# A change to a kernel

A Trainium2 kernel in raw Bass. Each change is traced through the code before it is run; then its result is given, and at the end why.

## The inputs

From the reference program:

~~~python
kernel_name = 'mk_macaron_d1_jaxref_r8_8198d4'
~~~

The reference program's inputs, by name, type and shape:

~~~text
L0_attn_x: float32 [2, 1024, 256]
L0_attn_Wq: float32 [256, 256]
L0_attn_bq: float32 [256]
L0_attn_Wk: float32 [256, 64]
L0_attn_bk: float32 [64]
L0_attn_Wv: float32 [256, 64]
L0_attn_bv: float32 [64]
L0_attn_Wo: float32 [256, 256]
L0_attn_bo: float32 [256]
L0_ffn_w_gate: float32 [256, 1024]
L0_ffn_w_up: float32 [256, 1024]
L0_ffn_w_down: float32 [1024, 256]
~~~

## The kernel

This version passes the check below. Parts that the changes do not touch are left out, as marked.

~~~python
import concourse.bass as bass
from concourse import mybir
from contextlib import ExitStack
F32 = mybir.dt.float32
F32R = mybir.dt.float32r
BF16 = mybir.dt.bfloat16
ALU = mybir.AluOpType
ACT = mybir.ActivationFunctionType
P = 128
EPS = 1e-5
ROPE_BASE = 10000.0
MASKED = -1.0e30
class Steps:
    def __init__(self, sem, per_round):
        self.sem, self.per_round, self.n = sem, per_round, 0
# ... lines 16 to 28 left out
class NormedChunks:
    def __init__(self, nc, ctx, tag, x, ident, N):
        _, self.TILES, self.C = x.shape
        self.x, self.ident, self.N = x, ident, N
        self.TPC = N // P
        self.KT = self.C // P
        TPC, C, KT = self.TPC, self.C, self.KT
        def sb(name, shape, dt):
            return ctx.enter_context(nc.sbuf_tensor(f"{tag}_{name}", shape, dt))
        def sem(name):
            return ctx.enter_context(nc.semaphore(f"{tag}_{name}"))
# ... lines 40 to 55 left out
        self.hi_ready = sem("xt_hi_ready")
        self.lo_ready = sem("xt_lo_ready")
# ... lines 58 to 79 left out
    def transpose(self, pe, c):
        pe.wait_ge(self.xn_ready, c + 1)
        for t in range(self.TPC):
            for k in range(self.KT):
                last = pe.transpose(self.xt_ps[:, k, t * P:(t + 1) * P], self.xn[:, t, k * P:(k + 1) * P],
                                    self.ident[:])
        last.then_inc(self.xt_done, 1)
# ... lines 87 to 96 left out
def ffn_phase(nc, tag, x, weights, ident, weights_ready, x_ready, out_rows):
    _, TILES, C = x.shape
    KT = C // P
    wg, wu, wd = weights
    BLKS = wd[0].shape[1]
    J = 4
    N = 512
    TPC = N // P
    CHUNKS = TILES // TPC
    assert BLKS == 2 and CHUNKS >= 3
    with ExitStack() as ctx:
        def sb(name, shape, dt):
            return ctx.enter_context(nc.sbuf_tensor(f"{tag}_{name}", shape, dt))
        def pb(name, shape, dt=F32):
            return ctx.enter_context(nc.psum_tensor(f"{tag}_{name}", shape, dt))
        def sem(name):
            return ctx.enter_context(nc.semaphore(f"{tag}_{name}"))
# ... lines 114 to 135 left out
        hi_ready = sem("hi_ready")
        lo_ready = sem("lo_ready")
        hs_free = sem("hs_free")
        y_done = sem("y_done")
        y_added = sem("y_added")
        stored = sem("stored")
        block = ctx.enter_context(nc.Block())
# ... lines 143 to 221 left out
        def _(dve):
            step = Steps(dve_step, per_round=BLKS * 10)
# ... lines 224 to 247 left out
            def add_down(c):
                dve.wait_ge(y_done, c + 1)
                rows = x[:, bass.ds(c * TPC, TPC), :].rearrange("p t c -> p (t c)")
# ... lines 251 to 277 left out
        def _(pool):
            def low_parts(c, blk):
                pool.wait_ge(hs_free, c * BLKS + blk + 1)
                for j in range(J):
                    pool.wait_ge(hi_ready, (c * BLKS + blk) * J + j + 1)
                    pool.tensor_tensor(hs_lo[:, blk, j, :], hs[:, j, :], hs_hi[:, blk, j, :].bitcast(F32),
                                       ALU.subtract).then_inc(lo_ready, 1)
            normed.exponents(pool)
            normed.inverse_deviation(pool, 0)
            with pool.Fori(0, CHUNKS - 1) as c:
                normed.inverse_deviation(pool, c + 1)
                low_parts(c, 0)
                low_parts(c, 1)
            low_parts(CHUNKS - 1, 0)
            low_parts(CHUNKS - 1, 1)
        @block.sync
        def _(sp):
            if out_rows is not None:
                with sp.Fori(0, CHUNKS) as c:
                    sp.wait_ge(y_added, c + 1)
                    sp.dma_start(out_rows[:, bass.ds(c * TPC, TPC), :],
                                 x[:, bass.ds(c * TPC, TPC), :]).then_inc(stored, 16)
                sp.wait_ge(stored, CHUNKS * 16)
            else:
                sp.wait_ge(y_added, CHUNKS)
def qkv_phase(nc, x, ident, wqkv, bias_cols, bv_row, cos_t, sin_t, q_rows, k_rows, v):
    w_hi, w_lo = wqkv
    N = 512
    B_T = x.shape[1] * P
    CHUNKS = B_T // N
    QM = 2
    UNITS = QM + 1
    _, KVH, _, HD = v.shape
    KV = KVH * HD
    with ExitStack() as ctx:
        def sb(name, shape, dt):
            return ctx.enter_context(nc.sbuf_tensor(f"qkv_{name}", shape, dt))
        def pb(name, shape, dt=F32):
            return ctx.enter_context(nc.psum_tensor(f"qkv_{name}", shape, dt))
        def sem(name):
            return ctx.enter_context(nc.semaphore(f"qkv_{name}"))
        normed = NormedChunks(nc, ctx, "qkv", x, ident, N)
        TPC, KT = normed.TPC, normed.KT
        biases = sb("biases", [P, 2 * UNITS], F32)
        bv = sb("bv", [P, KV], F32)
# ... lines 323 to 328 left out
        parts = sb("parts", [P, UNITS, 3, N], BF16)
# ... lines 330 to 335 left out
        turned_ready = sem("turned_ready")
        hi_ready = sem("hi_ready")
        rest_ready = sem("rest_ready")
        mid_ready = sem("mid_ready")
# ... lines 340 to 346 stand in the diff
            def units(c, first=False):
                normed.wait_split(pe, c)
                for u in range(UNITS):
                    if not (first and u < 2):
# ... lines 351 to 360 left out
            def values(c):
                pe.wait_ge(v_ready, c)
                col = 2 * UNITS * P
                for t in range(TPC):
                    rows = slice(t * P, (t + 1) * P)
# ... lines 366 to 378 left out
                values(c)
        @block.scalar
        def _(act):
            def part(c, u, i):
# ... lines 383 to 389 stand in the diff
                    act.activation(parts[:, u, 1, :], rest[:, u, :], ACT.Copy).then_inc(mid_ready, 1)
            with act.Fori(0, CHUNKS) as c:
                normed.high_parts(act, c)
                for u, i in ((0, 0), (1, 0), (0, 1), (2, 0), (1, 1), (2, 1)):
                    part(c, u, i)
        @block.vector
        def _(dve):
            def turn(c, u):
                n = c * UNITS + u
                dve.wait_ge(qk_done, n + 1)
                tokens = bass.ds(c * N, N)
                dve.scalar_tensor_tensor(out=by_cos[:, u, :], in0=qk_ps[u % 2][0][:], scalar=biases[:, 2 * u:2 * u + 1],
                                         in1=cos[:, tokens], op0=ALU.add, op1=ALU.mult)
                dve.scalar_tensor_tensor(out=by_sin[:, u, :], in0=qk_ps[u % 2][1][:],
                                         scalar=biases[:, 2 * u + 1:2 * u + 2], in1=sin[:, tokens],
                                         op0=ALU.add, op1=ALU.mult).then_inc(by_ready, 1)
            def lo_part(c, u):
                dve.wait_ge(mid_ready, c * UNITS + u + 1)
                dve.tensor_tensor(parts[:, u, 2, :], rest[:, u, :], parts[:, u, 1, :], ALU.subtract).then_inc(lo_ready, 1)
# ... lines 409 to 435 left out
        def _(pool):
            def add_turned(c, u):
                pool.wait_ge(by_ready, c * UNITS + u + 1)
                pool.tensor_tensor(turned[:, u, :], by_cos[:, u, :], by_sin[:, u, :], ALU.add).then_inc(turned_ready, 1)
            def leave_rest(c, u):
                pool.wait_ge(hi_ready, c * UNITS + u + 1)
                pool.tensor_tensor(rest[:, u, :], turned[:, u, :], parts[:, u, 0, :], ALU.subtract).then_inc(rest_ready, 1)
# ... lines 443 to 455 left out
            chunk(CHUNKS - 1, last=True)
        @block.sync
        def _(sp):
            sp.dma_start(biases[:], bias_cols).then_inc(tables_loaded, 16)
# ... lines 460 to 481 stand in the diff
    HEADS = q_rows.shape[0] // HD
    KVH = k_rows.shape[0] // HD
    B = q_rows.shape[2] // T
    GROUPS = B * KVH
    QPK = HEADS // KVH
    KB = T // P
# ... lines 488 to 496 stand in the diff
    CHUNK_FIRST = [[q for q, _, _ in S_UNITS].index(qc) for qc in range(QC)]
    CHUNK_LAST = [first - 1 for first in CHUNK_FIRST[1:]] + [SU - 1]
    M_UNITS = [(t, h, kc, min(N, (t + 1) * P - kc * N)) for t in range(KB) for kc in range(t // TPC + 1)
# ... lines 500 to 522 stand in the diff
        def pb(name, shape, dt=F32):
# ... lines 524 to 550 stand in the diff
        bo_loaded = sem("bo_loaded")
        v_staged = sem("v_staged")
        m_done = sem("m_done")
        m_taken = sem("m_taken")
        max_step = sem("max_step")
        shift_ready = sem("shift_ready")
        t_done = sem("t_done")
        shift_t_ready = sem("shift_t_ready")
        s_done = sem("s_done")
        exp_done = sem("exp_done")
# ... lines 561 to 566 stand in the diff
        def after(r, e):
            return (r, 1) if e == 0 else (r + 1, 0)
# ... lines 569 to 606 stand in the diff
                qc, kb, q0 = S_UNITS[u]
                n = g * SU + u
                if u == 0:
                    pe.wait_ge(v_staged, g + 1)
                if u in CHUNK_FIRST:
                    pe.wait_ge(o_taken, QC * g + qc)
                pe.wait_ge(exp_done, 2 * n + 2)
# ... lines 614 to 667 stand in the diff
                g = 2 * r + e
                step.n = (3 + 4) * e + 3 * qc
                dve.wait_ge(m_taken, g * MU + (MU if qc else MU_HALF))
                top = max_a[:, :, qc * TPC:(qc + 1) * TPC].rearrange("p h t -> p t h")
                if qc:
                    step.mark(dve.tensor_tensor(max_ab[:], top, max_b[:].rearrange("p h t -> p t h"), ALU.max))
                    dve.wait_ge(max_step, step.value(r))
                    top = max_ab[:]
                step.mark(dve.tensor_scalar(shift[qc][:, :, :, 0], top, -1.0, None, ALU.mult))
                dve.wait_ge(max_step, step.value(r))
                step.mark(dve.scalar_tensor_tensor(out=left[:], in0=top, scalar=-1.0, in1=shift[qc][:, :, :, 0],
                                                   op0=ALU.mult, op1=ALU.subtract))
                dve.wait_ge(max_step, step.value(r))
                step.mark(dve.tensor_copy(shift[qc][:, :, :, 1], left[:]))
                dve.wait_ge(max_step, step.value(r))
                dve.tensor_tensor(shift[qc][:, :, :, 2], left[:], shift[qc][:, :, :, 1], ALU.subtract)\
                   .then_inc(shift_ready, 1)
            def group(r, e):
                for m in range(MU):
                    m_unit(r, e, m)
# ... lines 688 to 693 stand in the diff
                group(r, 1)
        @block.scalar
        def _(act):
            def exponentials(r, e, u):
                g = 2 * r + e
                n = g * SU + u
                _, _, q0 = S_UNITS[u]
# ... lines 701 to 732 stand in the diff
            group(ROUNDS - 1, 0)
            group(ROUNDS - 1, 1, last=True)
        @block.gpsimd
        def _(pool):
            def mask(r, e, u):
# ... lines 738 to 744 stand in the diff
                g = 2 * r + e
                pool.tensor_copy(vs[e][:, :, 0:HD], v.rearrange("p h (b k) d -> p (h b k) d", b=B)
                                 [:, bass.ds(g * KB, KB), :]).then_inc(v_staged, 1)
            def add_bias(r, e):
                tile = x[:, bass.ds(2 * r + e, 1), :].rearrange("p a c -> p (a c)")
# ... lines 750 to 756 stand in the diff
                    if u == DIAGONAL[TPC - 1]:
                        add_bias(r, e)
            pool.memset(causal[:], 0.0).then_inc(masks_ready, 1)
            pool.wait_ge(masks_ready, 1)
            pool.affine_select(out=causal[:, N - P:], in_=causal[:, N - P:], compare_op=ALU.is_ge, fill=MASKED, base=0,
                               pattern=[[-1, P]], channel_multiplier=1).then_inc(masks_ready, 1)
            for e in range(2):
                pool.memset(sk[e][:], 1.0).then_inc(ones_ready, 1)
            for e in range(2):
                pool.memset(vs[e][:], 0.0).then_inc(ones_ready, 1)
            pool.wait_ge(ones_ready, 4)
            for e in range(2):
                pool.memset(vs[e][:, :, HD:HD + 1], 1.0).then_inc(ones_ready, 1)
# ... lines 770 to 772 left out
            with pool.Fori(0, ROUNDS - 1) as r:
                group(r, 0)
                group(r, 1)
            group(ROUNDS - 1, 0)
# ... lines 777 to 835 stand in the diff
        def pb(name, shape):
            return [ctx.enter_context(nc.psum_tensor(f"out_{name}{e}", shape, F32)) for e in range(2)]
        def sem(name):
            return ctx.enter_context(nc.semaphore(f"out_{name}"))
        sums = sb("sums", [P, KVH, P], F32)
        inverse = sb("inverse", [P, KVH * HPK, 1], F32)
        attn = sb("attn", [P, KVH * HPK, HD], F32)
        at_hi = sb("at_hi", [P, KT, P], F32R)
        at_lo = sb("at_lo", [P, KT, P], F32R)
# ... lines 845 to 851 stand in the diff
        at_done = sem("at_done")
        hi_ready = sem("hi_ready")
        lo_ready = sem("lo_ready")
        y_done = sem("y_done")
        y_added = sem("y_added")
        block = ctx.enter_context(nc.Block())
        ROUNDS = TILES // 2
# ... lines 859 to 902 stand in the diff
                        last = pe.matmul(y_ps[e][:], hs[:, k, :], ws[:, k, :], start=(i == 0), stop=(i == 3 * KT - 1))
                        i += 1
                last.then_inc(y_done, 1)
# ... lines 906 to 937 stand in the diff
        loaded = [ctx.enter_context(nc.semaphore(f"raw_loaded{n}")) for n in range(len(splits))]
        hi_done = ctx.enter_context(nc.semaphore("w_hi_done"))
        lo_done = ctx.enter_context(nc.semaphore("w_lo_done"))
        block = ctx.enter_context(nc.Block())
        pieces = [(n, read(raw), hi, lo) for n, (raw, (_, _, ps)) in enumerate(zip(raws, splits)) for read, hi, lo in ps]
        @block.sync
        def _(sp):
            sp.dma_start(x[:], x_rows).then_inc(x_loaded, 16)
            for raw, (rows, _, _), sem in zip(raws, splits, loaded):
                sp.dma_start(raw[:], rows).then_inc(sem, 16)
        @block.gpsimd
        def _(pool):
            make_identity(pool, ident, ident_ready)
            pool.wait_ge(ident_ready, 2)
            pool.tensor_copy(ident_bf[:], ident[:]).then_inc(ident_ready, 1)
        @block.scalar
        def _(act):
            for n, src, hi, _ in pieces:
                act.wait_ge(loaded[n], 16)
                act.activation(hi, src, ACT.Copy).then_inc(hi_done, 1)
        @block.vector
        def _(dve):
            for i, (n, src, hi, lo) in enumerate(pieces):
                dve.wait_ge(hi_done, i + 1)
                dve.tensor_tensor(lo, src, hi.bitcast(F32), ALU.subtract).then_inc(lo_done, 1)
# ... lines 963 to 969 stand in the diff
    KT, BLKS, J = C // P, HID // 512, 4
    KV = bv.shape[0]
    KVH = KV // HD
    with ExitStack() as ctx:
        def sb(name, shape, dt, on=ctx):
            return on.enter_context(nc.sbuf_tensor(name, shape, dt))
        def sem(name):
            return ctx.enter_context(nc.semaphore(name))
        x = sb("x", [P, TILES, C], F32)
        ident = sb("ident", [P, P], F32)
        ident_bf = sb("ident_bf", [P, P], BF16)
        parts = ("hi", "lo")
# ... lines 982 to 993 stand in the diff
                     w[0][:, k, b], w[1][:, k, b]) for b in range(BLKS) for k in range(KT)]
        def whole(w):
            return [(lambda raw: raw[:], w[0][:], w[1][:])]
        splits = [(w_gate.rearrange("(k p) n -> p k n", p=P), [P, KT, HID], by_blocks(wg)),
                  (w_up.rearrange("(k p) n -> p k n", p=P), [P, KT, HID], by_blocks(wu)),
                  (w_down.rearrange("(b p j) c -> p b j c", p=P, j=J), [P, BLKS, J, C], whole(wd)),
                  (w_qkv.rearrange("(k p) n -> p k n", p=P), [P, KT, w_qkv.shape[1]], whole(wqkv)),
# ... lines 1001 to 1012 stand in the diff
    inverse = (1.0 / np.float32(ROPE_BASE) ** (np.arange(0, HD, 2, dtype=np.float32) / np.float32(HD))).astype(np.float32)
    angles = np.outer(np.arange(T, dtype=np.float32), inverse).astype(np.float32)
    cos = np.repeat(np.cos(angles), 2, axis=1).T
# ... lines 1016 to 1020 left out
def kernel(**inputs):
# ... lines 1022 to 1026 left out
    B, T, C = x.shape
    HD = 8
    wq, wk, bq, bk = a["attn_Wq"], a["attn_Wk"], a["attn_bq"], a["attn_bk"]
    tiles = [wq[:, :P], wq[:, P:], np.concatenate([wk, wk], axis=1)]
    w_qkv = np.concatenate([w for t in tiles for w in (t, swapped(t))] + [a["attn_Wv"]], axis=1)
    b_tiles = [bq[:P], bq[P:], np.concatenate([bk, bk])]
    bias_cols = np.stack([b for t in b_tiles for b in (t, swapped(t))], axis=1)
    cos_t, sin_t = rope_tables(T, B, HD)
# ... lines 1035 to 1044 left out
~~~

## The check

Each version is built for the chip and then run in the instruction-level simulator with its race detector on. The run must end, and the outputs must be finite and agree with the reference within bounds. A version can fail by a data race, a semaphore race, a deadlock, NaN or inf, wrong values, a read of memory that it has not written, or a refusal by the build. The simulator fills memory that was never written with NaN and refuses most reads of bytes that still belong to an earlier tile.

## Change 1, to the kernel above

~~~diff
--- before.py
+++ after.py
@@ -340,7 +340,7 @@
         lo_ready = sem("lo_ready")
         v_ready = sem("v_ready")
         stored = [sem(f"stored{u}") for u in range(UNITS)]
-        Q_DMAS, K_DMAS = 3, 4
+        PARTS = 3
         block = ctx.enter_context(nc.Block())
         @block.tensor
         def _(pe):
@@ -383,7 +383,7 @@
                 n = c * UNITS + u
                 if i == 0:
                     act.wait_ge(turned_ready, n + 1)
-                    act.wait_ge(stored[u], 16 * (Q_DMAS if u < QM else K_DMAS) * c)
+                    act.wait_ge(stored[u], 16 * PARTS * c)
                     act.activation(parts[:, u, 0, :], turned[:, u, :], ACT.Copy).then_inc(hi_ready, 1)
                 else:
                     act.wait_ge(rest_ready, n + 1)
@@ -460,22 +460,20 @@
             sp.dma_start(bv[:], bv_row.partition_broadcast(P)).then_inc(tables_loaded, 16)
             sp.dma_start(cos[:], cos_t).then_inc(tables_loaded, 16)
             sp.dma_start(sin[:], sin_t).then_inc(tables_loaded, 16)
-            q_places = ((0, 1, 3),), ((3, 1, 2),), ((5, 1, 1),)
-            k_places = ((0, 3, 2), (5, 1, 1)), ((1, 3, 2),), ((2, 1, 1),)
             with sp.Fori(0, CHUNKS) as c:
                 tokens = bass.ds(c * N, N)
                 for u in range(UNITS):
-                    rows = q_rows[u * P:(u + 1) * P] if u < QM else k_rows
                     for part, ready in enumerate((hi_ready, mid_ready, lo_ready)):
+                        rows = (q_rows[u * P:(u + 1) * P, PARTS * part:PARTS * (part + 1), tokens] if u < QM
+                                else k_rows[:, part::PARTS, tokens])
+                        src = parts[:rows.shape[0], u, part, :]
                         sp.wait_ge(ready, c * UNITS + u + 1)
-                        for r0, step, times in (q_places if u < QM else k_places)[part]:
-                            src = parts[:rows.shape[0], u, part, :]
-                            sp.dma_start(rows[:, r0:r0 + step * (times - 1) + 1:step, tokens],
-                                         src[:, None, :].to_broadcast([rows.shape[0], times, N])).then_inc(stored[u], 16)
+                        sp.dma_start(rows, src[:, None, :].to_broadcast([rows.shape[0], PARTS, N]))\
+                          .then_inc(stored[u], 16)
             for u in range(UNITS):
-                sp.wait_ge(stored[u], 16 * (Q_DMAS if u < QM else K_DMAS) * CHUNKS)
+                sp.wait_ge(stored[u], 16 * PARTS * CHUNKS)
             sp.wait_ge(v_ready, CHUNKS)
-def attention_phase(nc, q_rows, k_rows, v, heads_out, ident_bf, x, bo_row, T, HD):
+def attention_phase(nc, q_rows, k_rows, v, sum_tiles, ident_bf, x, bo_row, T, HD):
     SPLIT = q_rows.shape[1]
     ROWS = SPLIT * HD
     SHIFT = 3
@@ -488,9 +486,8 @@
     N = 512
     QC = T // N
     TPC = N // P
-    HALF = P // 2
     SCALE = 1.0 / float(HD) ** 0.5
-    assert QPK == 4 and QC == 2 and GROUPS % 2 == 0 and ROWS + SHIFT <= HALF
+    assert QPK == 4 and QC == 2 and GROUPS % 2 == 0 and ROWS + SHIFT <= P
     S_UNITS = [(qc, kb, max(0, kb * P - qc * N)) for qc in range(QC) for kb in range(TPC * (qc + 1))]
     SU = len(S_UNITS)
     DIAGONAL = [u for u, (qc, kb, _) in enumerate(S_UNITS) if kb >= TPC * qc]
@@ -500,23 +497,31 @@
                for h in range(QPK)]
     MU = len(M_UNITS)
     MU_HALF = TPC * QPK
-    SLOTS = 4
-    M_AT = [[[] for _ in range(SLOTS)] for _ in range(SU)]
-    total = sum(N - q0 for _, _, q0 in S_UNITS)
+    AHEAD = 2
+    SHARES = (1 / 4, 1 / 4, 1 / 2)
+    width = [N - q0 for _, _, q0 in S_UNITS]
+    work = [width[u] + width[(u + AHEAD) % SU] for u in range(SU)]
     m_total = sum(n for *_, n in M_UNITS)
+    M_AT = [[[] for _ in SHARES] for _ in range(SU)]
     done = upto = 0
-    ahead = list(range(MU))
-    for u, (_, _, q0) in enumerate(S_UNITS):
-        for slot in range(SLOTS):
-            upto += (N - q0) / SLOTS
-            while ahead and done < m_total * upto / total:
-                m = ahead.pop(0)
+    left_over = list(range(MU))
+    order = [*range(SU - AHEAD, SU), *range(SU - AHEAD)]
+    for u in order:
+        for slot, share in enumerate(SHARES):
+            upto += work[u] * share
+            while left_over and done < m_total * upto / sum(work):
+                m = left_over.pop(0)
                 done += M_UNITS[m][3]
-                M_AT[u][slot].append(m)
-    M_AT[-1][-1] += ahead
-    SHIFT_SECOND = 0
-    SHIFT_FIRST = next(u for u in range(SU) if any(m >= MU_HALF for slot in M_AT[u] for m in slot)) + 1
-    assert SHIFT_SECOND < SHIFT_FIRST < SU - 1
+                M_AT[u][slot].append((1 + (u >= SU - AHEAD), m))
+    M_AT[SU - AHEAD - 1][-1] += [(1, m) for m in left_over]
+    SHIFT_AT = [next(u for u in order if any(m >= MU_HALF for slot in M_AT[u] for _, m in slot)) + 1, SU - AHEAD]
+    assert 0 < SHIFT_AT[0] < SU - AHEAD
+    M_BANKS = 3
+    M_FIRST = sum(len(slot) for u in order[:AHEAD] for slot in M_AT[u])
+    LENT = [M_FIRST + sum(len(slot) for units in M_AT[:SHIFT_AT[0]] for slot in units)
+            + sum(map(len, M_AT[SHIFT_AT[0]][:2])), sum(map(len, M_AT[SHIFT_AT[1]][:2]))]
+    LENT_START = [MU_HALF + QPK, M_FIRST - 1]
+    assert MU % M_BANKS == 0 and SU % (AHEAD + 1) == 0 and MU_HALF < LENT[0] < MU
     with ExitStack() as ctx:
         def sb(name, shape, dt):
             return ctx.enter_context(nc.sbuf_tensor(f"att_{name}", shape, dt))
@@ -524,27 +529,29 @@
             return ctx.enter_context(nc.psum_tensor(f"att_{name}", shape, dt))
         def sem(name):
             return ctx.enter_context(nc.semaphore(f"att_{name}"))
-        mq = [sb(f"mq{e}", [P, QPK // 2, T], BF16) for e in range(2)]
+        mq = [sb(f"mq{e}", [P, QPK, T], BF16) for e in range(2)]
         mk = [sb(f"mk{e}", [P, T], BF16) for e in range(2)]
-        sq = [sb(f"sq{e}", [P, QPK // 2, T], BF16) for e in range(2)]
+        sq = [sb(f"sq{e}", [P, QPK, T], BF16) for e in range(2)]
         sk = [sb(f"sk{e}", [P, T], BF16) for e in range(2)]
         vs = [sb(f"vs{e}", [P, KB, 32], F32) for e in range(2)]
-        probs = [sb(f"probs{e}", [P, QPK, N], F32) for e in range(2)]
+        probs = [sb(f"probs{i}", [P, QPK, N], F32) for i in range(AHEAD + 1)]
         causal = sb("causal", [P, N], F32)
-        scratch = [sb(f"scratch{i}", [P, N], BF16) for i in range(2)]
+        scratch = [sb(f"scratch{i}", [P, N], BF16) for i in range(M_BANKS)]
         max_a = sb("max_a", [P, QPK, KB], F32)
         max_b = sb("max_b", [P, QPK, TPC], F32)
         max_ab = sb("max_ab", [P, TPC, QPK], F32)
         left = sb("left", [P, TPC, QPK], F32)
         shift = [sb(f"shift{i}", [P, TPC, QPK, SHIFT], BF16) for i in range(QC)]
         shift_t = [sb(f"shift_t{i}", [QPK * SHIFT, N], BF16) for i in range(QC)]
+        sums = [sb(f"sums{qc}", [P, N], F32) for qc in range(QC)]
         bo = sb("bo", [P, x.shape[2]], F32)
         s_ps = [pb(f"s_ps{i}", [P, 2, N]) for i in range(2)]
-        m_ps = [pb(f"m_ps{i}", [P, N]) for i in range(2)]
+        m_ps = [pb(f"m_ps{i}", [P, N]) for i in range(M_BANKS)]
         o_ps = pb("o_ps", [P, N])
-        t_ps = pb("t_ps", [QPK * SHIFT, N], BF16)
+        t_ps = [ps[:QPK * SHIFT, :N // 2].bitcast(BF16) for ps in m_ps]
         masks_ready = sem("masks_ready")
         ones_ready = sem("ones_ready")
+        zeros_ready = sem("zeros_ready")
         m_loaded = [sem(f"m_loaded{e}") for e in range(2)]
         s_loaded = [sem(f"s_loaded{e}") for e in range(2)]
         shift_loaded = [sem(f"shift_loaded{i}") for i in range(QC)]
@@ -561,6 +568,7 @@
         masked = sem("masked")
         pv_done = sem("pv_done")
         o_taken = sem("o_taken")
+        sums_stored = [sem(f"sums_stored{qc}") for qc in range(QC)]
         passed = sem("passed")
         x_biased = sem("x_biased")
         block = ctx.enter_context(nc.Block())
@@ -569,38 +577,38 @@
         ROUNDS = GROUPS // 2
         @block.tensor
         def _(pe):
-            def m_unit(r, e, m):
+            def m_unit(r, e, m, lent=None):
                 g = 2 * r + e
                 t, h, kc, n = M_UNITS[m]
+                if lent is not None:
+                    pe.wait_ge(shift_t_ready, lent + 1)
                 if m == 0:
-                    pe.wait_ge(m_loaded[e], 16 * 4 * (r + 1))
-                if not (isinstance(g, int) and g * MU + m < 2):
-                    pe.wait_ge(m_taken, g * MU + m - 1)
-                rows = slice(HALF * (h % 2), HALF * (h % 2) + ROWS)
-                pe.matmul(m_ps[m % 2][:, :n], mq[e][rows, h // 2, t * P:(t + 1) * P],
-                          mk[e][rows, kc * N:kc * N + n], start=True, stop=True).then_inc(m_done, 1)
-            def transpose_shift(r, e, qc):
+                    pe.wait_ge(m_loaded[e], 16 * 2 * (r + 1))
+                if not (isinstance(g, int) and g * MU + m < M_BANKS):
+                    pe.wait_ge(m_taken, g * MU + m - M_BANKS + 1)
+                pe.matmul(m_ps[m % M_BANKS][:, :n], mq[e][:, h, t * P:(t + 1) * P], mk[e][:, kc * N:kc * N + n], start=True, stop=True).then_inc(m_done, 1)
+            def transpose_shift(r, e, qc, g1, m):
                 n = QC * (2 * r + e) + qc
                 pe.wait_ge(shift_ready, n + 1)
-                pe.wait_ge(shift_t_ready, n)
+                pe.wait_ge(m_taken, g1 * MU + m - M_BANKS + 1)
                 for t in range(TPC):
-                    last = pe.transpose(t_ps[:, t * P:(t + 1) * P],
+                    last = pe.transpose(t_ps[m % M_BANKS][:, t * P:(t + 1) * P],
                                         shift[qc][:, t, :, :].rearrange("p h s -> p (h s)"), ident_bf[:])
                 last.then_inc(t_done, 1)
+                return n
             def s_unit(r, e, u, pair):
                 g = 2 * r + e
                 n = g * SU + u
                 qc, kb, q0 = S_UNITS[u]
                 if pair == 0 and u == 0:
-                    pe.wait_ge(s_loaded[e], 16 * 4 * (r + 1))
+                    pe.wait_ge(s_loaded[e], 16 * 2 * (r + 1))
                 if pair == 0 and u in CHUNK_FIRST:
                     pe.wait_ge(shift_loaded[qc], 16 * QPK * (g + 1))
                 if not (isinstance(n, int) and n == 0):
                     pe.wait_ge(exp_done, 2 * n + pair - 1)
                 for half in range(2):
-                    rows = slice(HALF * half, HALF * half + ROWS + SHIFT)
-                    last = pe.matmul(s_ps[pair][:, half, q0:], sk[e][rows, kb * P:(kb + 1) * P],
-                                     sq[e][rows, pair, qc * N + q0:(qc + 1) * N], start=True, stop=True)
+                    last = pe.matmul(s_ps[pair][:, half, q0:], sk[e][:, kb * P:(kb + 1) * P],
+                                     sq[e][:, 2 * pair + half, qc * N + q0:(qc + 1) * N], start=True, stop=True)
                 last.then_inc(s_done, 1)
             def value_unit(r, e, u):
                 g = 2 * r + e
@@ -614,54 +622,58 @@
                 if u in DIAGONAL:
                     pe.wait_ge(masked, g * len(DIAGONAL) + DIAGONAL.index(u) + 1)
                 for h in range(QPK):
-                    last = pe.matmul(o_ps[32 * h:32 * (h + 1), q0:], vs[e][:, kb, :], probs[u % 2][:, h, q0:],
+                    last = pe.matmul(o_ps[32 * h:32 * (h + 1), q0:], vs[e][:, kb, :], probs[u % len(probs)][:, h, q0:],
                                      start=(u in CHUNK_FIRST), stop=(u in CHUNK_LAST))
                 last.then_inc(pv_done, 1)
-            def group(r, e, last=False):
+            def group(r, e, groups_left=GROUPS):
                 r1, e1 = after(r, e)
+                lent = None
                 for u in range(SU):
-                    def maxima(slot):
-                        if not last:
-                            for m in M_AT[u][slot]:
-                                m_unit(r1, e1, m)
-                    ru, eu, nu = (r, e, u + 1) if u < SU - 1 else (r1, e1, 0)
-                    ahead = u < SU - 1 or not last
-                    if ahead:
-                        s_unit(ru, eu, nu, 0)
-                    maxima(0)
-                    if ahead:
-                        s_unit(ru, eu, nu, 1)
-                    maxima(1)
-                    if u == SHIFT_SECOND:
-                        transpose_shift(r, e, 1)
-                    if u == SHIFT_FIRST and not last:
-                        transpose_shift(r1, e1, 0)
-                    maxima(2)
-                    value_unit(r, e, u)
-                    maxima(3)
-            pe.sem_inc(pv_done, 2)
+                    for slot in range(3):
+                        if slot < 2 and u + AHEAD < SU:
+                            s_unit(r, e, u + AHEAD, slot)
+                        elif slot < 2 and groups_left:
+                            s_unit(r1, e1, u + AHEAD - SU, slot)
+                        if slot == 2:
+                            if u == SHIFT_AT[0] and groups_left:
+                                lent = transpose_shift(r1, e1, 0, 2 * r1 + e1, LENT[0])
+                            if u == SHIFT_AT[1] and groups_left:
+                                lent = transpose_shift(r1, e1, 1, 2 * r1 + e1 + 1, LENT[1])
+                            value_unit(r, e, u)
+                        for ahead, m in M_AT[u][slot]:
+                            if ahead <= groups_left:
+                                m_unit(*((r1, e1) if ahead == 1 else (r + 1, e)), m, lent)
+                                lent = None
+            pe.sem_inc(pv_done, len(probs))
+            lent = None
             for m in range(MU):
-                m_unit(0, 0, m)
-                if m == MU_HALF + QPK:
-                    transpose_shift(0, 0, 0)
-            s_unit(0, 0, 0, 0)
-            s_unit(0, 0, 0, 1)
+                if m == LENT_START[0]:
+                    lent = transpose_shift(0, 0, 0, 0, m)
+                m_unit(0, 0, m, lent)
+                lent = None
+            for m in range(M_FIRST):
+                if m == M_FIRST - 1:
+                    lent = transpose_shift(0, 0, 1, 1, m)
+                m_unit(0, 1, m, lent)
+            for u in range(AHEAD):
+                s_unit(0, 0, u, 0)
+                s_unit(0, 0, u, 1)
             with pe.Fori(0, ROUNDS - 1) as r:
                 group(r, 0)
                 group(r, 1)
-            group(ROUNDS - 1, 0)
-            group(ROUNDS - 1, 1, last=True)
+            group(ROUNDS - 1, 0, groups_left=1)
+            group(ROUNDS - 1, 1, groups_left=0)
         @block.vector
         def _(dve):
             def m_unit(r, e, m):
                 t, h, kc, n = M_UNITS[m]
                 wait_apart(dve, m_done, (2 * r + e) * MU + m + 1, passed)
                 if kc == t // TPC:
-                    dve.tensor_tensor_reduce(out=scratch[m % 2][:, :n], in0=m_ps[m % 2][:, :n], in1=causal[:, N - n:],
+                    dve.tensor_tensor_reduce(out=scratch[m % M_BANKS][:, :n], in0=m_ps[m % M_BANKS][:, :n], in1=causal[:, N - n:],
                                              scale=1.0, scalar=-3.0e38, op0=ALU.add, op1=ALU.max,
                                              accum_out=max_a[:, h, t:t + 1]).then_inc(m_taken, 1)
                 else:
-                    dve.tensor_reduce(max_b[:, h, t - TPC:t - TPC + 1], m_ps[m % 2][:, :n], mybir.AxisListType.X,
+                    dve.tensor_reduce(max_b[:, h, t - TPC:t - TPC + 1], m_ps[m % M_BANKS][:, :n], mybir.AxisListType.X,
                                       ALU.max).then_inc(m_taken, 1)
             step = Steps(max_step, per_round=2 * (3 + 4))
             def split_maxima(r, e, qc):
@@ -688,6 +700,8 @@
                     if m == MU_HALF - 1:
                         split_maxima(r, e, 0)
                 split_maxima(r, e, 1)
+            for tile in (*mq, *mk, *sq):
+                dve.memset(tile[:], 0.0).then_inc(zeros_ready, 1)
             dve.wait_ge(masks_ready, 2)
             with dve.Fori(0, ROUNDS) as r:
                 group(r, 0)
@@ -701,32 +715,40 @@
                 act.wait_ge(pv_done, n + 1)
                 for pair in range(2):
                     act.wait_ge(s_done, 2 * n + pair + 1)
-                    act.activation(probs[u % 2][:, 2 * pair:2 * pair + 2, q0:], s_ps[pair][:, :, q0:], ACT.Exp,
+                    act.activation(probs[u % len(probs)][:, 2 * pair:2 * pair + 2, q0:], s_ps[pair][:, :, q0:], ACT.Exp,
                                    scale=SCALE).then_inc(exp_done, 1)
-            def take_shift(r, e, qc):
+            def take_shift(r, e, qc, m):
                 g = 2 * r + e
                 act.wait_ge(t_done, QC * g + qc + 1)
                 act.wait_ge(shift_loaded[qc], 16 * QPK * g)
-                act.activation(shift_t[qc][:], t_ps[:], ACT.Copy).then_inc(shift_t_ready, 1)
+                act.activation(shift_t[qc][:], t_ps[m % M_BANKS], ACT.Copy).then_inc(shift_t_ready, 1)
             def take_sums(r, e, qc):
                 g = 2 * r + e
-                act.wait_ge(pv_done, g * SU + CHUNK_LAST[qc] + 1 + 2)
-                act.activation(heads_out[:, bass.ds(g * T + qc * N, N)], o_ps[:], ACT.Copy).then_inc(o_taken, 1)
+                act.wait_ge(pv_done, g * SU + CHUNK_LAST[qc] + 1 + len(probs))
+                act.wait_ge(sums_stored[qc], 16 * g)
+                act.activation(sums[qc][:], o_ps[:], ACT.Copy).then_inc(o_taken, 1)
+            def store_sums(r, e, qc):
+                act.wait_ge(o_taken, QC * (2 * r + e) + qc + 1)
+                tile = e * KB + qc * TPC
+                act.dma_start(sum_tiles[tile:tile + TPC, :, bass.ds(r, 1), :].rearrange("t p a n -> p t (a n)"),
+                              sums[qc][:].rearrange("p (t n) -> p t n", n=P)).then_inc(sums_stored[qc], 16)
             def group(r, e, last=False):
                 r1, e1 = after(r, e)
                 for u in range(SU):
-                    if u < SU - 1:
-                        exponentials(r, e, u + 1)
+                    if u + AHEAD < SU:
+                        exponentials(r, e, u + AHEAD)
                     elif not last:
-                        exponentials(r1, e1, 0)
-                    if u == SHIFT_SECOND:
-                        take_shift(r, e, 1)
-                    if u == SHIFT_FIRST and not last:
-                        take_shift(r1, e1, 0)
+                        exponentials(r1, e1, u + AHEAD - SU)
+                    if u in SHIFT_AT and not last:
+                        qc = SHIFT_AT.index(u)
+                        take_shift(r1, e1, qc, LENT[qc])
                     if u in CHUNK_LAST:
                         take_sums(r, e, CHUNK_LAST.index(u))
-            take_shift(0, 0, 0)
-            exponentials(0, 0, 0)
+                        store_sums(r, e, CHUNK_LAST.index(u))
+            for qc in range(QC):
+                take_shift(0, 0, qc, LENT_START[qc])
+            for u in range(AHEAD):
+                exponentials(0, 0, u)
             with act.Fori(0, ROUNDS - 1) as r:
                 group(r, 0)
                 group(r, 1)
@@ -738,7 +760,7 @@
                 g = 2 * r + e
                 _, _, q0 = S_UNITS[u]
                 wait_apart(pool, exp_done, 2 * (g * SU + u) + 2, passed)
-                blk = probs[u % 2][:, :, q0:q0 + P]
+                blk = probs[u % len(probs)][:, :, q0:q0 + P]
                 pool.affine_select(out=blk, in_=blk, compare_op=ALU.is_ge, fill=0.0, base=0,
                                    pattern=[[0, QPK], [1, P]], channel_multiplier=-1).then_inc(masked, 1)
             def stage_values(r, e):
@@ -750,7 +772,7 @@
                 pool.tensor_tensor(tile, tile, bo[:], ALU.add).then_inc(x_biased, 1)
             def group(r, e, last=False):
                 if not last:
-                    pool.wait_ge(pv_done, (2 * r + e) * SU + 2)
+                    pool.wait_ge(pv_done, (2 * r + e) * SU + len(probs))
                     stage_values(*after(r, e))
                 for u in DIAGONAL:
                     mask(r, e, u)
@@ -777,59 +799,61 @@
             group(ROUNDS - 1, 1, last=True)
         @block.sync
         def _(sp):
-            q_groups = q_rows.rearrange("(g i j d) r t -> g j (d r) i t", i=QPK // 2, j=2, d=HD)
+            q_groups = q_rows.rearrange("(g i d) r t -> g (d r) i t", i=QPK, d=HD)
             k_groups = k_rows.rearrange("(g d) r t -> g (d r) t", d=HD)
+            LOADS = 2
             def load_m(r, e):
                 tokens = slice(e * T, (e + 1) * T)
-                for half in range(2):
-                    rows = slice(HALF * half, HALF * half + ROWS)
-                    sp.dma_start(mq[e][rows], q_groups[bass.ds(r, 1), half, :, :, tokens]
-                                 .rearrange("g r i t -> r (g i) t")).then_inc(m_loaded[e], 16)
-                    sp.dma_start(mk[e][rows], k_groups[bass.ds(r, 1), :, tokens]
-                                 .rearrange("g r t -> r (g t)")).then_inc(m_loaded[e], 16)
+                sp.dma_start(mq[e][:ROWS], q_groups[bass.ds(r, 1), :, :, tokens]
+                             .rearrange("g r i t -> r (g i) t")).then_inc(m_loaded[e], 16)
+                sp.dma_start(mk[e][:ROWS], k_groups[bass.ds(r, 1), :, tokens]
+                             .rearrange("g r t -> r (g t)")).then_inc(m_loaded[e], 16)
             def copy_s(r, e):
-                sp.wait_ge(m_loaded[e], 16 * 4 * (r + 1))
-                for half in range(2):
-                    rows = slice(HALF * half, HALF * half + ROWS)
-                    sp.dma_start(sq[e][rows], mq[e][rows]).then_inc(s_loaded[e], 16)
-                    sp.dma_start(sk[e][rows], mk[e][rows]).then_inc(s_loaded[e], 16)
+                sp.wait_ge(m_loaded[e], 16 * LOADS * (r + 1))
+                sp.dma_start(sq[e][:ROWS], mq[e][:ROWS]).then_inc(s_loaded[e], 16)
+                sp.dma_start(sk[e][:ROWS], mk[e][:ROWS]).then_inc(s_loaded[e], 16)
             def load_shift(r, e, qc):
                 sp.wait_ge(shift_t_ready, QC * (2 * r + e) + qc + 1)
                 for h in range(QPK):
-                    row = HALF * (h % 2) + ROWS
-                    sp.dma_start(sq[e][row:row + SHIFT, h // 2, qc * N:(qc + 1) * N],
+                    sp.dma_start(sq[e][ROWS:ROWS + SHIFT, h, qc * N:(qc + 1) * N],
                                  shift_t[qc][h * SHIFT:(h + 1) * SHIFT, :]).then_inc(shift_loaded[qc], 16)
+            def next_m(r, e):
+                sp.wait_ge(s_loaded[e], 16 * LOADS * (r + 1))
+                sp.wait_ge(m_done, MU * (2 * r + e + 1))
+                load_m(r + 1, e)
             def group(r, e, loads=True, last=False):
-                g = 2 * r + e
                 r1, e1 = after(r, e)
-                load_shift(r, e, 1)
                 if not last:
-                    sp.wait_ge(s_done, 2 * SU * g)
+                    sp.wait_ge(s_done, 2 * SU * (2 * r + e))
                     copy_s(r1, e1)
+                    load_shift(r1, e1, 0)
+                    load_shift(r1, e1, 1)
                 if loads:
-                    sp.wait_ge(s_loaded[e], 16 * 4 * (r + 1))
-                    sp.wait_ge(m_done, MU * (g + 1))
-                    load_m(r + 1, e)
-                if not last:
-                    load_shift(r1, e1, 0)
+                    next_m(r1, e1)
             sp.dma_start(bo[:], bo_row.partition_broadcast(P)).then_inc(bo_loaded, 16)
+            sp.wait_ge(zeros_ready, 6)
             load_m(0, 0)
             load_m(0, 1)
             sp.wait_ge(ones_ready, 2)
             copy_s(0, 0)
             load_shift(0, 0, 0)
-            with sp.Fori(0, ROUNDS - 1) as r:
+            load_shift(0, 0, 1)
+            next_m(0, 0)
+            with sp.Fori(0, ROUNDS - 2) as r:
                 group(r, 0)
                 group(r, 1)
+            group(ROUNDS - 2, 0)
+            group(ROUNDS - 2, 1, loads=False)
             group(ROUNDS - 1, 0, loads=False)
             group(ROUNDS - 1, 1, loads=False, last=True)
-            sp.wait_ge(o_taken, QC * GROUPS)
+            for qc in range(QC):
+                sp.wait_ge(sums_stored[qc], 16 * GROUPS)
             sp.wait_ge(x_biased, GROUPS)
-def output_phase(nc, heads_out, wo, ident, x, KVH, HD):
+def output_phase(nc, sum_tiles, wo, ident, x, HD):
     _, TILES, C = x.shape
     KT = C // P
+    KVH = sum_tiles.shape[2]
     HPK = C // HD // KVH
-    tiles = heads_out.rearrange("p (h n) -> p h n", h=KVH)
     with ExitStack() as ctx:
         def sb(name, shape, dt):
             return [ctx.enter_context(nc.sbuf_tensor(f"out_{name}{e}", shape, dt)) for e in range(2)]
@@ -845,7 +869,7 @@
         sums_ps = pb("sums_ps", [P, KVH, P])
         at_ps = pb("at_ps", [P, KT, P])
         y_ps = pb("y_ps", [P, C])
-        staged = sem("staged")
+        loaded = [sem(f"loaded{e}") for e in range(2)]
         sums_done = sem("sums_done")
         inverse_ready = sem("inverse_ready")
         attn_ready = sem("attn_ready")
@@ -859,44 +883,46 @@
         def skewed(engine, steps):
             S = len(steps) - 1
             FIRST = (S + 3) // 2
-            def tile(n, e, low=0, high=len(steps)):
+            def tile(r, n, low=0, high=len(steps)):
                 for k in range(low, high):
-                    steps[k](n - k, (e - k) % 2)
+                    steps[k](r + (n - k) // 2, (n - k) % 2)
             for n in range(2 * FIRST):
-                tile(n, n % 2, high=min(n, S) + 1)
+                tile(0, n, high=min(n, S) + 1)
             with engine.Fori(FIRST, ROUNDS) as r:
-                tile(2 * r, 0)
-                tile(2 * r + 1, 1)
-            for n in range(TILES, TILES + S):
-                tile(n, n % 2, low=n - TILES + 1)
-        def before(engine, signal, n):
-            if not (isinstance(n, int) and n < 2):
-                engine.wait_ge(signal, n - 1)
-        @block.gpsimd
-        def _(pool):
-            def stage(n, e):
-                before(pool, sums_done, n)
-                pool.tensor_copy(sums[e][:], tiles[:, :, bass.ds(n * P, P)]).then_inc(staged, 1)
-            skewed(pool, [stage])
+                tile(r, 0)
+                tile(r, 1)
+            for n in range(S):
+                tile(ROUNDS, n, low=n + 1)
+        def before(engine, signal, r, e):
+            if not (isinstance(r, int) and r < 1):
+                engine.wait_ge(signal, 2 * r + e - 1)
+        @block.sync
+        def _(sp):
+            def load(r, e):
+                before(sp, sums_done, r, e)
+                sp.dma_start(sums[e][:], sum_tiles[bass.ds(2 * r + e, 1)].rearrange("a p h n -> p (a h) n"))\
+                  .then_inc(loaded[e], 16)
+            skewed(sp, [load])
+            sp.wait_ge(y_added, TILES)
         @block.tensor
         def _(pe):
-            def transpose_sums(n, e):
-                pe.wait_ge(staged, n + 1)
-                before(pe, attn_ready, n)
+            def transpose_sums(r, e):
+                pe.wait_ge(loaded[e], 16 * (r + 1))
+                before(pe, attn_ready, r, e)
                 for h in range(KVH):
                     last = pe.transpose(sums_ps[e][:, h, :], sums[e][:, h, :], ident[:])
                 last.then_inc(sums_done, 1)
-            def transpose_attn(n, e):
-                pe.wait_ge(attn_ready, n + 1)
-                before(pe, lo_ready, n)
+            def transpose_attn(r, e):
+                pe.wait_ge(attn_ready, 2 * r + e + 1)
+                before(pe, lo_ready, r, e)
                 flat = attn[e][:].rearrange("p h d -> p (h d)")
                 for k in range(KT):
                     last = pe.transpose(at_ps[e][:, k, :], flat[:, k * P:(k + 1) * P], ident[:])
                 last.then_inc(at_done, 1)
-            def project(n, e):
-                pe.wait_ge(hi_ready, n + 1)
-                pe.wait_ge(lo_ready, n + 1)
-                before(pe, y_added, n)
+            def project(r, e):
+                pe.wait_ge(hi_ready, 2 * r + e + 1)
+                pe.wait_ge(lo_ready, 2 * r + e + 1)
+                before(pe, y_added, r, e)
                 i = 0
                 for k in range(KT):
                     for hs, ws in ((at_hi[e], wo[0]), (at_hi[e], wo[1]), (at_lo[e], wo[0])):
@@ -906,32 +932,29 @@
             skewed(pe, [transpose_sums, transpose_attn, project])
         @block.scalar
         def _(act):
-            def high_part(n, e):
-                act.wait_ge(at_done, n + 1)
-                before(act, y_done, n)
+            def high_part(r, e):
+                act.wait_ge(at_done, 2 * r + e + 1)
+                before(act, y_done, r, e)
                 act.activation(at_hi[e][:], at_ps[e][:], ACT.Copy).then_inc(hi_ready, 1)
             skewed(act, [high_part])
         @block.vector
         def _(dve):
-            def divide(n, e):
-                dve.wait_ge(sums_done, n + 1)
-                before(dve, at_done, n)
+            def divide(r, e):
+                dve.wait_ge(sums_done, 2 * r + e + 1)
+                before(dve, at_done, r, e)
                 rows = sums_ps[e][:].rearrange("p g (j d) -> p (g j) d", j=HPK)
                 dve.reciprocal(inverse[e][:], rows[:, :, HD:HD + 1]).then_inc(inverse_ready, 1)
-                dve.wait_ge(inverse_ready, n + 1)
+                dve.wait_ge(inverse_ready, 2 * r + e + 1)
                 dve.tensor_tensor(attn[e][:], rows[:, :, 0:HD], inverse[e][:].to_broadcast([P, KVH * HPK, HD]),
                                   ALU.mult).then_inc(attn_ready, 1)
-            def low_part(n, e):
-                dve.wait_ge(hi_ready, n + 1)
+            def low_part(r, e):
+                dve.wait_ge(hi_ready, 2 * r + e + 1)
                 dve.tensor_tensor(at_lo[e][:], at_ps[e][:], at_hi[e][:].bitcast(F32), ALU.subtract).then_inc(lo_ready, 1)
-            def add(n, e):
-                dve.wait_ge(y_done, n + 1)
-                tile = x[:, bass.ds(n, 1), :].rearrange("p a c -> p (a c)")
+            def add(r, e):
+                dve.wait_ge(y_done, 2 * r + e + 1)
+                tile = x[:, bass.ds(2 * r + e, 1), :].rearrange("p a c -> p (a c)")
                 dve.tensor_tensor(tile, y_ps[e][:], tile, ALU.add).then_inc(y_added, 1)
             skewed(dve, [divide, low_part, add])
-        @block.sync
-        def _(sp):
-            sp.wait_ge(y_added, TILES)
 def load_phase(nc, x, x_rows, ident, ident_bf, splits, x_loaded, ident_ready, weights_ready):
     with ExitStack() as ctx:
         raws = [ctx.enter_context(nc.sbuf_tensor(f"raw{n}", shape, F32)) for n, (_, shape, _) in enumerate(splits)]
@@ -963,7 +986,7 @@
             dve.wait_ge(lo_done, len(pieces))
             dve.wait_ge(ident_ready, 3)
             dve.sem_inc(weights_ready, 1)
-def build(nc, x_in, w_qkv, bias_cols, bv, w_o, bo, w_gate, w_up, w_down, cos_t, sin_t, out, HD=8, SPLIT=6):
+def build(nc, x_in, w_qkv, bias_cols, bv, w_o, bo, w_gate, w_up, w_down, cos_t, sin_t, out, HD=8, SPLIT=9):
     B, T, C = x_in.shape
     TILES = B * T // P
     HID = w_gate.shape[1]
@@ -982,12 +1005,15 @@
         wg = [sb(f"wg_{n}", [P, KT, BLKS, J, P], F32R) for n in parts]
         wu = [sb(f"wu_{n}", [P, KT, BLKS, J, P], F32R) for n in parts]
         wd = [sb(f"wd_{n}", [P, BLKS, J, C], F32R) for n in parts]
-        wqkv = [sb(f"wqkv_{n}", [P, KT, w_qkv.shape[1]], F32R) for n in parts]
         wo = [sb(f"wo_{n}", [P, KT, C], F32R) for n in parts]
+        v = sb("v", [P, KVH, TILES, HD], F32)
+        until_qkv = ctx.enter_context(ExitStack())
+        wqkv = [sb(f"wqkv_{n}", [P, KT, w_qkv.shape[1]], F32R, until_qkv) for n in parts]
         x_loaded, ident_ready, weights_ready = sem("x_loaded"), sem("ident_ready"), sem("weights_ready")
         x_rows = x_in.rearrange("b (t p) c -> p (b t) c", p=P)
         out_rows = out.rearrange("b (t p) c -> p (b t) c", p=P)
         q_rows = nc.dram_tensor("q_rows", [C, SPLIT, B * T], BF16).ap()
+        sum_tiles = nc.dram_tensor("sum_tiles", [TILES, P, KVH, P], F32).ap()
         k_rows = nc.dram_tensor("k_rows", [KV, SPLIT, B * T], BF16).ap()
         def by_blocks(w):
             return [(lambda raw, k=k, b=b: raw[:, k, b * 512:(b + 1) * 512].rearrange("q (p j) -> q j p", j=J),
@@ -1001,12 +1027,10 @@
                   (w_o.rearrange("(k p) n -> p k n", p=P), [P, KT, C], whole(wo))]
         load_phase(nc, x, x_rows, ident, ident_bf, splits, x_loaded, ident_ready, weights_ready)
         ffn_phase(nc, "ffn1", x, (wg, wu, wd), ident, weights_ready, x_loaded, None)
-        with ExitStack() as attention:
-            v = sb("v", [P, KVH, TILES, HD], F32, attention)
-            qkv_phase(nc, x, ident, wqkv, bias_cols, bv, cos_t, sin_t, q_rows, k_rows, v)
-            heads_out = sb("heads_out", [P, KVH * B * T], F32, attention)
-            attention_phase(nc, q_rows, k_rows, v, heads_out, ident_bf, x, bo, T, HD)
-            output_phase(nc, heads_out, wo, ident, x, KVH, HD)
+        qkv_phase(nc, x, ident, wqkv, bias_cols, bv, cos_t, sin_t, q_rows, k_rows, v)
+        until_qkv.close()
+        attention_phase(nc, q_rows, k_rows, v, sum_tiles, ident_bf, x, bo, T, HD)
+        output_phase(nc, sum_tiles, wo, ident, x, HD)
         ffn_phase(nc, "ffn2", x, (wg, wu, wd), ident, weights_ready, x_loaded, out_rows)
 def rope_tables(T, B, HD):
     import numpy as np
~~~

### Trace

1. The hunks in order.
- qkv: `Q_DMAS, K_DMAS` become `PARTS = 3`; ACT's `stored[u]` wait and SP's stores to `q_rows`/`k_rows` change.
- Attention constants: `HALF` goes; `AHEAD`, `SHARES`, `SHIFT_AT`, `LENT`, `LENT_START` and `M_BANKS = 3` come, and `M_AT` is filled anew.
- Buffers: `mq`/`sq` become [P, QPK, T]; there are three `probs`, three `m_ps`, and `t_ps` as views of `m_ps`; `sums`, `zeros_ready` and `sums_stored` are new.
- PE: `m_unit`, `transpose_shift`, `s_unit`, `value_unit`, `group` and the prologue.
- DVE: banks mod 3, six memsets. ACT: `take_shift`, `take_sums`, `store_sums`. Pool: `probs` index, `pv_done` wait. SP: loads regrouped.
- Output phase: SP loads from `sum_tiles` replace the pool staging; tile indices become (r, e).
- `build`: `SPLIT=9`, `sum_tiles` in DRAM, `until_qkv` scope.

2. Sizes. `QC == 2` with N = 512 gives T = 1024, KB = 8, TPC = 4. The tiles of wq give C = 256, and doubling wk to P columns gives KV = 64, so KVH = 8 and QPK = 4. `tokens = slice(e * T, (e + 1) * T)` with `bass.ds(r, 1)` over kv heads needs B = 2. Hence GROUPS = 16, ROUNDS = 8, SU = 12, MU = 48, MU_HALF = 16, and ROWS + SHIFT = 72 + 3 = 75 ≤ 128.

3. qkv stores. Each unit u now issues one DMA per part, three per chunk, so ACT's `16 * PARTS * c` and SP's final `16 * PARTS * CHUNKS` both fit. q holds the order h,h,h,m,m,m,l,l,l and k holds h,m,l three times, so all nine products occur. All nine rows are written.

4. Schedule by hand. Widths are 512,384,256,128,512,512,512,512,512,384,256,128, so `work` is 768,512,768,640,1024,1024,1024,896,768,512,768,512, with sum 9216. `m_total` is 5120 + 13312 = 18432, a ratio of 2. The order is 10, 11, 0 to 9.
- u=10: slot 0 limit 384 takes m0,1,2; slot 1 limit 768 takes m3,4; slot 2 limit 1536 takes m5,6,7.
- u=11: m8; m9; m10. So `M_FIRST` = 11.
- u=0: 11; 12; 13. u=1: 14; none; 15. u=2: 16; 17; 18. u=3: 19; 20; 21 to 24.
- `SHIFT_AT` = [3, 10]. `LENT[0]` = 11 + 8 + 2 = 21, and `LENT[1]` = 3 + 2 = 5. `LENT_START` = [20, 10]. The asserts hold.

5. Does the lent bank match its borrower? At u=3 slot 2 the next unit is m21, in bank 0; at u=10 slot 2 it is m5 of group g+2, in bank 2. ACT's `take_shift(r1, e1, qc, LENT[qc])` reads the same banks, and the prologue's 20 and 10 agree too. The borrower waits `shift_t_ready >= lent + 1`, so ACT's read precedes PE's next write. The transpose waits until m-3 has been taken by DVE, so no two engines meet in that bank in steady state.

6. PSUM: `s_ps` uses 4 banks, `m_ps` 3 and `o_ps` 1, so all 8 are used. The transpose output is [12, 512] bf16 with unit step and even runs, which the Trainium skill's PSUM page says lands each element at its own address.

7. Zero padding. Six memsets (two each of mq, mk, sq) raise `zeros_ready` to 6, and SP waits for 6 before its first load. Rows 75 to 127 of `sq` stay 0 against 1.0 in `sk`, adding nothing; rows 72 to 74 carry the shift. The full 128-row contraction reads only written bytes.

8. Steady loop on SP. `group(r, e)` waits `s_done` 24·g, copies g+1, stores both shifts, and loads group g+3 after `m_done` reaches 48·(g+2). PE first needs group g+2's data at u=10 of group g; that load was issued in SP's code for group g-1, after ACT took the shift at u=10 of g-1. Both are earlier in PE's order. The loop ends at r = 5, loading up to round 7, and the unrolled groups load only (7,1). No cycle is found here.

9. `probs` and sums. `pv_done` starts at 3 and SU % 3 = 0, so `pv_done >= n + 1` means unit n-3 is finished. `take_sums` adds the same 3. ACT waits `sums_stored[qc] >= 16 * g` before overwriting, and SP waits 16·16 at the end before the output phase reads DRAM.

10. The tail on PE: `group(ROUNDS - 1, 0, groups_left=1)`. Here `if ahead <= groups_left` drops the units with ahead = 2, since group 16 does not exist. Is the shift at u=10 limited the same way? It is guarded by `if u == SHIFT_AT[1] and groups_left:`, which is true with 1. It calls `transpose_shift(r1, e1, 1, 2 * r1 + e1 + 1, LENT[1])` with (r1, e1) = (7, 1), so g1 = 16 and m = 5.

11. That call executes `pe.wait_ge(m_taken, g1 * MU + m - M_BANKS + 1)`, which is 16·48 + 5 - 3 + 1 = 771. DVE increments `m_taken` once per `m_unit`, and its loop `Fori(0, ROUNDS)` with two groups of 48 gives 16·48 = 768 in all. No other printed line increments it. Could the value be lower for another `LENT[1]`? Only a length of 2 or less would satisfy it, and step 4 gives 5.

12. So PE stops at u=10 of group 14. `t_done` for group 15, qc 1 never arrives. ACT's `take_shift` at u=10 then waits for ever, as do SP's `load_shift(7, 1, 1)` and the value units. Nothing else can release PE.

13. Output phase. `skewed` with S = 2 has FIRST = 2: the prologue runs n = 0 to 3, the loop runs 2 to 7, and the tail runs n = 0,1 with `low=n + 1`. Each step covers tiles 0 to 15 once. `loaded[e] >= 16 * (r + 1)` counts one DMA per tile, closing that place.

14. Weighing. The data paths and bank lending hold through the steady rounds. The wait for 771 on a semaphore that ends at 768 is certain on every schedule, and no earlier race or bad read was found. The forecast is that the run hangs near the end of the attention phase.

Verdict before the run: it deadlocks (chance of passing: 3 in 100).

### Result

The version deadlocked.

~~~text
DeadlockException: Deadlock detected!
simulate(): machine quiescent with 13 timeline(s) still parked — deadlock:
  The program has branches, so an instruction said to be still to come may never run.
  Core 0: PE is stuck at I-3182 (Matmult, kernel.py:595): att_m_taken (Sem165) is 768 and must be >= 771. Everything found on this core that adds to it has run; DVE I-6664 (ISA, kernel.py:672) is the last in program order.
  Core 0: PL is stuck at I-4714 (EventSemaphore, just before kernel.py:764): att_exp_done (Sem171) is 362 and must be >= 364. ACT I-4405 (Activation, kernel.py:718) would add 1, but comes 3 instructions after I-4401, where ACT is stuck; 21 more instructions would add to it.
  Core 0: SP is stuck at I-4904 (DMACopy, kernel.py:818): att_shift_t_ready (Sem169) is 31 and must be >= 32. ACT I-4402 (Activation, kernel.py:724) would add 1, but comes 1 instruction after I-4401, where ACT is stuck.
  Core 0: ACT is stuck at I-4401 (EventSemaphore, just before kernel.py:724): att_t_done (Sem168) is 31 and must be >= 32. PE I-3185 (Matmult, kernel.py:595) would add 1, but comes 3 instructions after I-3182, where PE is stuck.
  Core 0: DVE is
~~~

## Trying a fix

Steps 10 to 12 found it: PE awaits 771 on `att_m_taken`, stuck at DVE's final 768. ACT and SP lack the last shift, and Pool trails ACT. Group 15's last unit used the lent bank, 47 % 3 = 2, so the repair must cap the wait at `MU * GROUPS`.

~~~diff
--- before.py
+++ after.py
@@ -591,5 +591,6 @@
                 n = QC * (2 * r + e) + qc
                 pe.wait_ge(shift_ready, n + 1)
-                pe.wait_ge(m_taken, g1 * MU + m - M_BANKS + 1)
+                taken = g1 * MU + m - M_BANKS + 1
+                pe.wait_ge(m_taken, min(taken, MU * GROUPS) if isinstance(taken, int) else taken)
                 for t in range(TPC):
                     last = pe.transpose(t_ps[m % M_BANKS][:, t * P:(t + 1) * P],
~~~

The capped count 768 is reached once DVE has read group 15's last maximum, and that read is also the last use of bank 2, so the transpose starts on a free bank and ACT reads the same one. Loop rounds keep their symbolic count, and the prologue counts stay below 768. The tail of attention and the output phase have not yet run, so a second fault there is the main risk; their printed counts close. Chance of passing: 85 in 100.

The patched version passed the check.

The run confirms that the version now ends with right values in the simulator; it was not run on a chip. The patch cures the fault: the last transpose's wait on `m_taken` now ends with the final read of bank 2, so no overlap or part of the change is given up. The cap is not the only repair, as "must cap" says: `split_maxima` waits for 768 on `m_taken` before it raises `shift_ready` to 32, so the last transpose's wait on `shift_ready` already covers that read. The forecast says the tail of attention had "not yet run"; it had run on PE as far as u = 10 of group 14. The printed code shows no second place to mend.

## Why change 1 failed

The rule that decides the case follows from the code's count: a wait for more than all the increments of a semaphore never passes. The Trainium skill's page on hangs lists unsatisfiable semaphore waits as a usual cause, and a chip would hang too.

Before the change, `t_ps` was a bank of its own, and `transpose_shift` waited only on `shift_ready` and `shift_t_ready`, so no wait of the transpose counted the maxima of a later group.

The trace in hindsight. The forecast was right. Steps 10 and 11 decided it, and they hold: the last round keeps the shift but loses the borrower's units. Step 12's consequences for ACT and SP match as well.

Recounted from the code, `work` sums to 9216, `m_total` is 18432, `M_FIRST` is 11, `LENT` is [21, 5] and `SHIFT_AT` is [3, 10]; all agree with step 4. Step 7 says that SP waits for 6 before its first load; the load of `bo` goes out before that wait, but `bo` is not one of the zeroed tiles, and both `load_m` calls follow the wait. The first run settles that the steady loops end and that PE reaches group 14, where step 8 had only found no cycle. The patched version, which differs only in the cap, passes through the output phase of step 13 as well.

To carry over. When a software-pipelined kernel is unrolled at its end and some units are dropped, recompute with last-round numbers every wait threshold that indexes into the dropped units, and compare it with the total of increments.
